# A change to a kernel

A Trainium2 kernel in raw Bass. Each change is traced through the code before it is run; then its result is given, and at the end why.

## The inputs

From the reference program:

~~~python
kernel_name = 'mk_conv_attn_hybrid_d4_conv_nhwc256_r4_5ef033'
~~~

The reference program's inputs, by name, type and shape:

~~~text
x: float32 [2, 16, 16, 64]
L0_conv_W_lk: float32 [64, 64]
L0_conv_W_rk: float32 [64, 64]
L0_conv_W_lv: float32 [64, 64]
L0_conv_W_rv: float32 [64, 64]
L0_conv_W_out: float32 [64, 64]
L0_conv_ln_agg_g: float32 [64]
L0_conv_ln_agg_b: float32 [64]
L0_conv_W1: float32 [64, 128]
L0_conv_b1: float32 [128]
L0_conv_W2: float32 [128, 64]
L0_conv_b2: float32 [64]
L0_conv_ln2_g: float32 [64]
L0_conv_ln2_b: float32 [64]
L1_conv_Wq: float32 [64, 64]
L1_conv_q_bias: float32 [64]
L1_conv_Wk: float32 [64, 64]
L1_conv_Wv: float32 [64, 64]
L1_conv_v_bias: float32 [64]
L1_conv_Wo: float32 [64, 64]
L1_conv_bo: float32 [64]
L2_attn_Wq: float32 [64, 512]
L2_attn_Wk: float32 [64, 512]
L2_attn_Wv: float32 [64, 512]
L2_attn_Wu: float32 [512, 64]
L2_attn_bu: float32 [64]
L2_ffn_Wr: float32 [64, 8]
L2_ffn_br: float32 [8]
L2_ffn_ln_g: float32 [8, 64]
L2_ffn_ln_b: float32 [8, 64]
L2_ffn_W1: float32 [8, 64, 256]
L2_ffn_b1: float32 [8, 256]
L2_ffn_W2: float32 [8, 256, 64]
L2_ffn_b2: float32 [8, 64]
L3_attn_norm_w: float32 [6, 64]
L3_attn_in_proj_w: float32 [6, 64, 256]
L3_attn_conv_w: float32 [6, 128, 4]
L3_attn_conv_b: float32 [6, 128]
L3_attn_x_proj_w: float32 [6, 128, 48]
L3_attn_dt_proj_w: float32 [6, 16, 128]
L3_attn_dt_proj_b: float32 [6, 128]
L3_attn_A_log: float32 [6, 128, 16]
L3_attn_D: float32 [6, 128]
L3_attn_out_proj_w: float32 [6, 128, 64]
L3_attn_norm_f_w: float32 [64]
L3_ffn_Wr: float32 [64, 8]
L3_ffn_br: float32 [8]
L3_ffn_W1: float32 [8, 64, 128]
L3_ffn_b1: float32 [8, 128]
L3_ffn_W2: float32 [8, 128, 64]
L3_ffn_b2: float32 [8, 64]
L3_ffn_gamma: float32 [64]
L3_ffn_beta: float32 [64]
~~~

## The kernel

This version passes the check below. Parts that the changes do not touch are left out, as marked.

~~~python
from contextlib import ExitStack
import numpy as np
import concourse.bass as bass
from concourse import mybir
F32 = mybir.dt.float32
BF16 = mybir.dt.bfloat16
ALU = mybir.AluOpType
ACT = mybir.ActivationFunctionType
AX = mybir.AxisListType
P = 128
B, GRID, D = 2, 16, 64
N = GRID * GRID
HALF = N // P
NG = HALF * B
H8 = 8
NE = 8
# ... lines 17 to 39 left out
    def of(self, tensor, name, rows=P):
        a, n = self.at[name]
        return tensor[0:rows, a:a + n]
CONST = Columns([("ident", P), ("heads", P), ("pairs", P), ("rope", 4 * N),
                 ("fold", D), ("experts", 4 * P), ("before", NE * NE), ("pick", 32)])
W0 = Columns([("lk", P), ("lv", P), ("rk", P), ("rv", P), ("out", P), ("w1", P), ("w2", D), ("b1", 1)])
W1 = Columns([("q", P), ("qs", P), ("k", P), ("ks", P), ("v", P), ("o", 2 * D), ("qb", 1), ("qsb", 1)])
W2 = Columns([("q", 512), ("k", 512), ("v", 512), ("u", 4 * D)])
W3 = Columns([("wr", NE), ("w1", NE * HID2), ("w2", 2 * NE * D), ("b1", 2 * NE), ("g", NE), ("b", NE), ("b2", D)])
W5 = Columns([("wr", B * NE), ("w1", NE * P), ("w2", NE * D), ("b1", NE), ("b2", D)])
# ... lines 50 to 53 left out
def hybrid(nc, x, const, w0, w1, w2, w3, w5, wm, rows, out):
    ctx = ExitStack()
    with ctx:
# ... lines 57 to 59 left out
        routed = nc.dram_tensor("routed", (NE, 2 * N), F32, kind="Internal").ap()
        sems = {}
        def sem(name):
            if name not in sems:
                sems[name] = ctx.enter_context(nc.semaphore(name))
            return sems[name]
        cst = sb("cst", [P, CONST.size])
        w0t, w1t, w2t = sb("w0t", [P, W0.size]), sb("w1t", [P, W1.size]), sb("w2t", [P, W2.size])
        w3t, w5t = sb("w3t", [P, W3.size]), sb("w5t", [P, W5.size])
        wmt = [sb(f"wmt{k}", [P, WM.size]) for k in range(2)]
        rowt = sb("rowt", [P, ROWS.size])
        X = sb("X", [P, HALF, B, D])
        Y = sb("Y", [P, HALF, B, D])
        Z = sb("Z", [P, HALF, B, D])
        T2a = sb("T2a", [P, N])
        T2b = sb("T2b", [P, N])
        big = sb("big", [P, 6 * 4096])
        stats = sb("stats", [P, 9, NG, 6])
        mv = sb("mv", [P, 9, NG, 2])
        lnv = sb("lnv", [P, 9, NG])
        rstd = sb("rstd", [P, 9, NG])
        small = sb("small", [P, 512])
        b1e_t = sb("b1e", [P, 2 * NE])
        b1e = b1e_t[:]
        pick_b = sb("pick_b", [P, 32], BF16)
        PS = ctx.enter_context(nc.psum_tensor("PS", [P, 8, 512], F32))
        ident = CONST.of(cst, "ident")
        rope = CONST.of(cst, "rope").rearrange("p (t n) -> p t n", t=4)
        lane_mask = sb("lane_mask", [P, 4])
        edge_heads = (0, 5, 1, 4, 2, 7, 3, 6)
        def row(name):
            n = ROWS.at[name][1]
            return ROWS.of(rowt, name).unsqueeze(1).to_broadcast([P, NG, n])
        def groups(tm):
            return tm[:].rearrange("p a b c -> p (a b) c")
        Xg, Yg, Zg = groups(X), groups(Y), groups(Z)
# ... lines 96 to 116 left out
        PAIRS, HEADS = B * H8, 2 * B * H8
        T2 = (T2a, T2b)
# ... lines 119 to 126 left out
        oT = big[:, 14336:16384].rearrange("p (c b n) -> p c b n", c=4, b=B)
        hid = big[:, 0:8192].rearrange("p (e b n) -> p e b n", e=16, b=B)
        w1g = big[:, 8192:10240]
        yT = big[:, 10496:12544].rearrange("p (e n) -> p e n", e=4)
        wT = big[0:NE, 12544:13056]
        wide = big[:, 14336:16384].rearrange("p (e n) -> p e n", e=4)
# ... lines 133 to 148 left out
        sp_u, sp_m = PS[:, 7, 0:N], two("sp_m", [P, N])
        ht = two("ht", [P, N + 4])
        hs2 = two("hs2", [P, HALF, P])
        xds, stack = two("xds", [P, N]), two("stack", [P, N], BF16)
        rest = sb("rest", [64, N])
        wcv, alog, amat = two("wcv", [P, 2 * P]), two("alog", [P, DS]), two("amat", [P, DS])
        dmat = two("dmat", [P, P])
        ssq, msq, rms = two("ssq", [P, 2]), two("msq", [P, 2]), two("rms", [P, 2])
        hbias = two("hbias", [P, 1])
        half_t, power_t = sb("half_t", [P, 1]), sb("power_t", [P, 1])
        sqs = sb("sqs", [P, HALF, D])
        eps_t, eps2_t, zero_t, quad_t = sb("eps_t", [P, 1]), sb("eps2_t", [P, 1]), sb("zero_t", [P, 1]), sb("quad_t", [P, 8])
        da = [PS[:, 2 * t:2 * t + 2].rearrange("p c (s n) -> p (c s) n", n=N) for t in range(2)]
        BCv = PS[:, 4:6].rearrange("p c (s n) -> p (c s) n", n=N)
        yps, idle_ps = PS[:, 6, 0:N], PS[:, 6, N:2 * N]
        ups, xd = PS[:, 7, 0:N], PS[0:112, 7, 0:N]
        tr, zps, dtp = (PS[:, 7, N:2 * N] for _ in range(3))
        hidp = PS[:, 7, 0:P].rearrange("p (a c) -> p a c", a=HALF)
# ... lines 167 to 172 stand in the diff
        @block.sync
        def _(sp):
            xin = x.rearrange("b (a r) c d -> (r c) a b d", a=HALF)
            for a in range(HALF):
                sp.dma_start(X[:, a], xin[:, a]).then_inc(sem("ld_x"), 16)
            nid = CONST.at["rope"][0]
            sp.dma_start(cst[:, P:nid], const[:, P:nid]).then_inc(sem("ld_ident"), 16)
            sp.dma_start(w0t[:, 4 * P:], w0[:, 4 * P:]).then_inc(sem("ld_rows"), 16)
            sp.dma_start(rowt[:], rows.partition_broadcast(P)).then_inc(sem("ld_rows"), 16)
            sp.dma_start(cst[:, nid:], const[:, nid:]).then_inc(sem("ld_const"), 16)
            sp.dma_start(w1t[:], w1).then_inc(sem("ld_w1"), 16)
            sp.dma_start(w2t[:], w2).then_inc(sem("ld_w2"), 16)
            sp.dma_start(w3t[:], w3).then_inc(sem("ld_w3"), 16)
            for k in range(2):
                sp.dma_start(wmt[k][:], wm[k]).then_inc(sem(f"ld_wm{k}"), 16)
            sp.dma_start(w5t[:], w5).then_inc(sem("ld_w5"), 16)
# ... lines 189 to 197 stand in the diff
                    sp.wait_ge(sem("m_hid"), 2 * n - 2)
                    sp.dma_start(wmt[n % 2][:], wm[n]).then_inc(sem(f"ld_wm{n % 2}"), 16)
                sp.wait_ge(sem("m_xds"), u + 1)
                sp.dma_start(spill[b], xds[b][SG:DS + 2 * SG, :]).then_inc(sem("st_B"), 16)
                sp.wait_ge(sem("st_B"), 16 * (u + 1))
                for g in range(1, NSG):
                    rows_of = spill[b, SG * (g - 1):SG * g].rearrange("s n -> (s n)")
                    sp.dma_start(bsp[b][:, SG * (g - 1):SG * g].rearrange("p s n -> p (s n)"),
                                 rows_of.partition_broadcast(P)).then_inc(sem(f"ld_B{b}{g}"), 16)
                rows_of = spill[b, DS:DS + SG].rearrange("s n -> (s n)")
                sp.dma_start(csp[b][:].rearrange("p s n -> p (s n)"),
                             rows_of.partition_broadcast(P)).then_inc(sem(f"ld_C{b}"), 16)
            oview = out.rearrange("b (a r) c d -> (r c) a b d", a=HALF)
            for a in range(HALF):
                sp.wait_ge(sem("result"), a + 1)
                sp.dma_start(oview[:, a], Z[:, a]).then_inc(sem("stored"), 16)
            sp.wait_ge(sem("stored"), 16 * HALF)
        @block.tensor
        def _(pe):
# ... lines 217 to 221 left out
            def by_batch(dst, weights, src):
                for b in range(B):
                    r = slice(64 * b, 64 * b + 64)
                    last = pe.matmul(dst(b), weights(r), src[r], start=True, stop=True)
                return last
            def spare(bank, count):
                for _ in range(count):
                    pe.matmul(PS[:, bank, N:2 * N], ident, CONST.of(cst, "rope")[:, 0:N], start=True, stop=True)
            to_T2(X, PS[:, 0, 0:N], "ld_x", 16 * (HALF + 1), "turned")
# ... lines 231 to 240 left out
            for i, c in enumerate(strips):
# ... lines 242 to 247 left out
            spare(7, 2)
# ... lines 249 to 251 left out
            for i, c in enumerate(strips):
# ... lines 253 to 273 left out
            spare(7, 4)
            to_T2(Y, PS[:, 2, 0:N], "ln_out", 1, "turned")
            pe.wait_ge(sem("turned_sb"), 2)
            by_batch(lambda b: PS[:, 5 + b, 0:N], lambda r: W0.of(w0t, "w1")[r], T2b).then_inc(sem("f0_h"), 1)
# ... lines 278 to 281 left out
                    last = pe.matmul(PS[:, 4, g * D:(g + 1) * D], mlp_hid[:, b, a * P:(a + 1) * P],
                                     W0.of(w0t, "w2"), start=True, stop=True)
            last.then_inc(sem("f0_y"), 1)
            spare(7, 4)
            to_T2(X, PS[:, 3, 0:N], "ln_out", 2, "turned")
            spare(7, 1)
            pe.wait_ge(sem("g_stats"), 1)
            pe.matmul(PS[:, 6, 0:2], CONST.of(cst, "pairs"), mv[:, 8, 0, 0:2], start=True, stop=True).then_inc(
                sem("g_pair"), 1)
            spare(7, 3)
            pe.wait_ge(sem("g_x"), 1)
            pe.wait_ge(sem("ld_w1"), 16)
            for t, name in enumerate(("q", "qs", "k", "ks")):
                last = pe.matmul(PS[:, t // 2, (t % 2) * N:(t % 2 + 1) * N], W1.of(w1t, name), T2a[:],
                                 start=True, stop=True)
                if t % 2:
                    last.then_inc(sem("r_proj"), 1)
            for a in range(HALF):
# ... lines 300 to 306 stand in the diff
                if p == 1:
                    pe.wait_ge(sem("r_vs"), 3)
                b = p // 4
                pair = edge_heads[2 * (p % 4):2 * (p % 4) + 2]
                pe.wait_ge(sem("r_qm"), max(h % 4 for h in pair) + 1)
                for a in range(2):
                    for t, h in enumerate(pair):
                        r = slice(64 * b + 32 * (h // 4), 64 * b + 32 * (h // 4) + 32)
                        one = pe.matmul(PS[:, 2 * (p % 2) + t, a * N:(a + 1) * N], qm[r, h % 4, a * P:(a + 1) * P],
                                        roped[r, 1], start=True, stop=True)
                        if a == 1:
                            one.then_inc(sem("h_score"), 1)
            def r_values(p):
                b = p // 4
                for m in range(2):
                    for t, h in enumerate(edge_heads[2 * (p % 4):2 * (p % 4) + 2]):
                        j = 32 * (h % 4)
                        last = pe.matmul(PS[j:j + 32, 4 + b, (h // 4) * N:(h // 4 + 1) * N], vpad[:, m, b, h],
                                         probsT[:, (2 * p + t) % 4, m], start=(m == 0), stop=(m == 1))
                return last
            wo = W1.of(w1t, "o").rearrange("p (g c) -> p g c", g=2)
            wu = W2.of(w2t, "u").rearrange("p (c e) -> p c e", c=4)
            def edge_out(b):
                pe.wait_ge(sem("r_oT"), b + 1)
                for a in range(HALF):
                    for g in range(2):
                        last = pe.matmul(PS[:, 4 + b, a * D:(a + 1) * D], opad[:, 2 * b + g, a * P:(a + 1) * P],
                                         wo[:, g], start=(g == 0), stop=(g == 1))
                last.then_inc(sem("r_out"), 1)
            def wide_out(b):
# ... lines 337 to 345 stand in the diff
                    last = pe.transpose(PS[:, 4 + b, N + a * P:N + (a + 1) * P], hs2[b][:, a], ident)
                last.then_inc(sem("turned"), 1)
            def project_qk(b, half):
                for c in range(2):
                    for t, name in enumerate(("q", "k")):
                        r = slice(64 * t, 64 * t + 64)
                        last = pe.matmul(PS[:, 2 * half + t, c * N:(c + 1) * N],
                                         W2.of(w2t, name)[r, (2 * half + c) * P:(2 * half + c + 1) * P], T2[b][r],
                                         start=True, stop=True)
                last.then_inc(sem("a_proj"), 1)
            def project_v(b, a):
                r = slice(64 * a, 64 * a + 64)
                pe.matmul(PS[:, 4 + b], T2[b][r, a * P:(a + 1) * P], W2.of(w2t, "v")[r],
                          start=True, stop=True).then_inc(sem("a_v"), 1)
            def a_scores(p):
                b, c = divmod(p, 4)
                if c < 2:
                    pe.wait_ge(sem("a_q"), 2 * b + c + 1)
# ... lines 364 to 371 left out
            def a_values(p):
# ... lines 373 to 375 left out
                if p >= 1:
                    pe.wait_ge(sem("a_oT"), p)
                for m in range(2):
                    for t in range(2):
                        h = 2 * c + t
                        last = pe.matmul(PS[64 * t:64 * t + 64, 4, (p % 2) * N:(p % 2 + 1) * N], v2[:, m, b, h * D:(h + 1) * D],
                                         probsT[:, (2 * p + t) % 4, m], start=(m == 0), stop=(m == 1))
                return last
            half = PAIRS // 2
            scores = lambda p: r_scores(p) if p < half else a_scores(p - half)
            values = lambda p: r_values(p) if p < half else a_values(p - half)
            for p in range(-1, PAIRS + 1):
                joint = {7: 0, 11: 1}.get(p)
                if joint is not None:
                    turn(joint)
                elif p + 1 < PAIRS:
                    if p >= 1:
# ... lines 393 to 403 stand in the diff
                        pe.wait_ge(sem("h_norm"), 2 * i + 2)
                        if i >= 2:
                            pe.wait_ge(sem("h_pT"), i - 1)
                        for a in range(2):
                            for m in range(2):
                                last = pe.transpose(PS[:, 6 + t, m * N + a * P:m * N + (a + 1) * P],
                                                    probs[:, t, a, m * P:(m + 1) * P], ident)
                        last.then_inc(sem("h_t"), 1)
                    if t == 0 and joint is not None:
                        pe.wait_ge(sem("ld_w2"), 16)
                        pe.wait_ge(sem("turned_sb"), 3 + joint)
                        pe.wait_ge(sem("h_exp"), 4 * p)
                        project_qk(joint, 0)
                    if t == 0 and p >= 1:
                        pe.wait_ge(sem("h_pT"), 2 * p)
                        values(p - 1).then_inc(sem("h_av"), 1)
                    if t == 0 and joint is not None:
                        project_v(joint, 0)
                if joint is not None:
                    pe.wait_ge(sem("h_exp"), 4 * p + 4)
                    project_qk(joint, 1)
# ... lines 425 to 440 stand in the diff
            for a in range(HALF):
                for b in range(B):
                    g = a * B + b
                    last = pe.matmul(PS[:, b, 32 + a * NE:32 + (a + 1) * NE], T2a[64 * b:64 * b + 64, a * P:(a + 1) * P],
                                     W3.of(w3t, "wr")[64 * b:64 * b + 64], start=True, stop=True)
            last.then_inc(sem("x_logit"), 1)
            pe.wait_ge(sem("turned_sb"), 6)
# ... lines 448 to 481 stand in the diff
            columns = [slice(b * N + a * P, b * N + (a + 1) * P) for a in range(HALF) for b in range(B)]
# ... lines 483 to 493 stand in the diff
                    last = pe.transpose(tr[:, a * P:(a + 1) * P], hs2[b][:, a], ident)
                last.then_inc(sem("m_tr"), 1)
            def prep_in(u, k, b, layers):
                pe.wait_ge(sem("m_ht"), u * 2 + 2)
                pe.wait_ge(sem("m_wc"), layers)
                pe.matmul(ups, wcv[k][:, 0:P], ht[b][:, 3:3 + N], start=True, stop=False)
                pe.matmul(ups, wcv[k][:, P:2 * P], ht[b][:, 1:1 + N], start=False, stop=True)
                pe.matmul(zps, WM.of(wmt[k], "inz", 64), ht[b][0:64, 3:3 + N], start=True, stop=True)\
                    .then_inc(sem("m_zp"), 1)
            def prep_x(u, k, b):
                pe.wait_ge(sem("m_uc"), u + 1)
                pe.wait_ge(sem("m_zs"), u + 1)
                pe.matmul(xd, WM.of(wmt[k], "xp"), uc[b][:], start=True, stop=True).then_inc(sem("m_xd"), 1)
            def prep_dt(u, k, b):
                pe.wait_ge(sem("m_xds"), u + 1)
                pe.matmul(dtp, WM.of(wmt[k], "dtw")[96:112], xds[b][96:112], start=True, stop=True).then_inc(sem("m_dtp"), 1)
            def spread_b(u, b):
# ... lines 511 to 528 left out
            def keep_awake(count):
                for _ in range(count):
                    pe.matmul(idle_ps, ident, CONST.of(cst, "rope")[:, 0:N], start=True, stop=True)
# ... lines 532 to 594 left out
            spare(1, 5)
# ... lines 596 to 601 left out
            for e in range(NE):
# ... lines 603 to 606 left out
                last = by_batch(lambda b: pair_of(y_bank[e // 2], e % 2)[:, b],
                                lambda r: W5.of(w5t, "w1")[r, e * P:(e + 1) * P], T2a)
# ... lines 609 to 617 left out
            spare(1, 1)
            pe.wait_ge(sem("y_ys"), 1)
            pe.wait_ge(sem("y_b2w"), 1)
            for a in range(HALF):
                last = pe.matmul(PS[:, 5, a * P:(a + 1) * P], T2b[:, a * P:(a + 1) * P], ident,
# ... lines 623 to 626 left out
        def _(v):
            seen = [0]
            def ln_mean(j, src):
                for g in range(NG):
                    v.bn_stats(stats[:, j, g], src[:, g]).then_inc(sem("ln_stats"), 1)
                for g in range(NG):
                    v.wait_ge(sem("ln_stats"), seen[0] + g + 1)
                    v.bn_aggr(mv[:, j, g], stats[:, j, g]).then_inc(sem("ln_aggr"), 1)
                seen[0] += NG
                v.wait_ge(sem("ln_aggr"), seen[0])
            def ln_scale(n, j, src, dst):
                v.wait_ge(sem("ln_rstd"), n)
                v.tensor_tensor(dst, src, rstd[:, j].unsqueeze(2).to_broadcast([P, NG, D]), ALU.mult)\
                    .then_inc(sem("ln_norm"), 1)
            def ln(n, j, src, dst, gain=None, shift=None):
                ln_mean(j, src)
                mean = mv[:, j, :, 0:1].to_broadcast([P, NG, D])
# ... lines 644 to 654 left out
            def chain(ins):
                steps[0] += 1
                ins.then_inc(sem("v_chain"), 1)
                v.wait_ge(sem("v_chain"), steps[0])
            v.wait_ge(sem("turned"), 1)
            v.tensor_copy(T2a[:], PS[:, 0, 0:N]).then_inc(sem("turned_sb"), 1)
            v.tensor_reduce(group_mask[:], ident.rearrange("p (k q) -> p k q", k=4), AX.X, ALU.add).then_inc(sem("consts0"), 1)
            v.wait_ge(sem("e_proj"), 2)
            v.wait_ge(sem("e_projs"), 1)
            for i, c in enumerate(strips):
# ... lines 665 to 670 left out
            chain(v.tensor_reduce(edge_max, PS[:, 3].rearrange("p (a q) -> p q a", a=GRID), AX.X, ALU.max))
# ... lines 672 to 674 left out
            for i in range(8):
# ... lines 676 to 679 left out
                if i == 6:
                    v.wait_ge(sem("tables"), 10)
                    v.reciprocal(edge_rate, edge_sum).then_inc(sem("tables"), 1)
            number = edge_num.rearrange("p (k n q) -> p n k q", k=4, n=2)
            rates = ratet.rearrange("p (n k q) -> p n k q", n=2, k=4)
            for i in range(4, 6):
                v.wait_ge(sem("e_ev"), i + 1)
                v.tensor_reduce(number[:, 1, i - 4], strip(ev, i).rearrange("p a q -> p q a"), AX.X, ALU.add)\
# ... lines 688 to 695 left out
            chain(v.tensor_tensor(Yg, Xg, PS[:, 1, 0:NG * D].rearrange("p (g c) -> p g c", g=NG), ALU.add))
# ... lines 697 to 699 left out
            v.tensor_copy(T2b[:], PS[:, 2, 0:N]).then_inc(sem("turned_sb"), 1)
            chain(v.tensor_tensor(Yg, Yg, row("b2"), ALU.add))
            v.wait_ge(sem("f0_y"), 1)
            chain(v.tensor_tensor(Xg, Yg, PS[:, 4, 0:NG * D].rearrange("p (g c) -> p g c", g=NG), ALU.add))
            ln(2, 1, Xg, Xg, "ln2_g", "ln2_b")
# ... lines 705 to 738 left out
            def half_mean(j, b):
                for a in range(HALF):
                    v.bn_stats(stats[:, j, a * B + b], X[:, a, b]).then_inc(sem("ln_stats"), 1)
# ... lines 742 to 745 left out
            def top(i):
                v.wait_ge(sem("h_score"), i + 1)
                v.tensor_reduce(rowmax[:, i], PS[:, i % 4].rearrange("p (a m) -> p a m", a=2), AX.X,
                                ALU.max, negate=True).then_inc(sem("h_max"), 1)
            def normalise(j):
                v.wait_ge(sem("h_exp"), 2 * j + 2)
                v.reciprocal(rowinv[:, j], rowsum[:, j]).then_inc(sem("h_inv"), 1)
# ... lines 753 to 759 left out
            def take_values(p):
                b, c = divmod(p, 4)
                v.wait_ge(sem("h_av"), PAIRS // 2 + p + 1)
                v.tensor_copy(oT[:, c, b], PS[:, 4, (p % 2) * N:(p % 2 + 1) * N]).then_inc(sem("a_oT"), 1)
            def edge_residual(b):
                v.wait_ge(sem("r_out"), b + 1)
                chain(v.tensor_tensor(X[:, :, b], X[:, :, b], PS[:, 4 + b, 0:2 * D].rearrange("p (a c) -> p a c", a=HALF),
                                      ALU.add))
                half_mean(2, b)
            def edge_scale(b):
                v.wait_ge(sem("ln_aggr"), seen[0])
                v.wait_ge(sem("ln_rstd"), 3 + b)
                for a in range(HALF):
                    g = a * B + b
                    last = v.tensor_scalar(hs2[b][:, a].rearrange("p (c e) -> p c e", c=2),
                                           X[:, a, b].unsqueeze(1).to_broadcast([P, 2, D]),
                                           mv[:, 2, g, 0:1], rstd[:, 2, g:g + 1], ALU.subtract, ALU.mult)
                last.then_inc(sem("ln_norm"), 1)
            def take_turned(b):
                v.wait_ge(sem("turned"), 4 + b)
                v.tensor_copy(T2[b][:], PS[:, 4 + b, N:2 * N]).then_inc(sem("turned_sb"), 1)
            def take_keys(b, half):
                v.wait_ge(sem("a_proj"), 2 * b + half + 1)
                v.tensor_copy(kT[:, 2 * half:2 * half + 2, b], PS[:, 2 * half + 1].rearrange("p (c n) -> p c n", c=2))\
                    .then_inc(sem("a_k"), 1)
            def take_v(b, a):
                v.wait_ge(sem("a_v"), 2 * b + a + 1)
                v.tensor_copy(v2[:, a, b], PS[:, 4 + b]).then_inc(sem("a_vs"), 1)
            def wide_bias(b):
                chain(v.tensor_tensor(X[:, :, b], X[:, :, b], ROWS.of(rowt, "bu").unsqueeze(1).to_broadcast([P, HALF, D]),
                                      ALU.add))
# ... lines 791 to 797 stand in the diff
                if joint is not None:
                    normalise(i - 1)
                    take_keys(joint, 0)
                    take_v(joint, 0)
                    take_keys(joint, 1)
                if i < HEADS:
                    top(i)
                if i == 0:
                    chain(v.tensor_tensor(Xg, Xg, row("bo"), ALU.add))
                if i >= 1 and joint is None:
                    normalise(i - 1)
                if i >= 4 and i % 2 == 0:
                    p = i // 2 - 2
                    if p in (3, 7):
                        take_edge_values(p // 4)
                    elif p >= PAIRS // 2:
                        take_values(p - PAIRS // 2)
                if i in (12, 20):
                    edge_residual(i // 8 - 1)
                if i in (14, 22):
                    edge_scale(i // 8 - 1)
                if i in (15, 23):
# ... lines 820 to 825 stand in the diff
                    wide_residual(0)
            take_values(PAIRS // 2 - 1)
            wide_bias(1)
            wide_residual(1)
            v.wait_ge(sem("ln_aggr"), seen[0])
            chain(v.tensor_tensor(Zg, Xg, mv[:, 3, :, 0:1].to_broadcast([P, NG, D]), ALU.subtract))
# ... lines 832 to 839 stand in the diff
            v.tensor_copy(T2b[:], PS[:, 3, 0:N]).then_inc(sem("turned_sb"), 1)
            per = lambda ap, n=NG: ap.rearrange("p (g e) -> p g e", g=n)
            def over(ap, n=NG):
                return ap.unsqueeze(2).to_broadcast([P, n, NE])
            def softmax_shift(dst, src, top, n):
                chain(v.tensor_reduce(top, per(src, n), AX.X, ALU.max))
                chain(v.tensor_tensor(per(dst, n), per(src, n), over(top, n), ALU.subtract))
            def top2(mask, p, n, gt, eq):
                sh = [P, n, NE, NE]
                mine = per(p, n).unsqueeze(3).to_broadcast(sh)
                other = per(p, n).unsqueeze(2).to_broadcast(sh)
                view = lambda t: t.rearrange("p (g e j) -> p g e j", g=n, e=NE)
                before = CONST.of(cst, "before").rearrange("p (e j) -> p e j", e=NE).unsqueeze(1).to_broadcast(sh)
                v.tensor_tensor(view(gt), other, mine, ALU.is_gt).then_inc(sem("consts0"), 1)
                chain(v.tensor_tensor(view(eq), other, mine, ALU.is_equal))
                chain(v.tensor_tensor(view(eq), view(eq), before, ALU.mult))
                chain(v.tensor_tensor(gt, gt, eq, ALU.add))
                chain(v.tensor_reduce(mask, view(gt), AX.X, ALU.add))
                chain(v.tensor_scalar(mask, mask, 1.5, None, ALU.is_lt))
            lg, pr, wts, msk = rt(0, 32), rt(32, 32), rt(64, 32), rt(96, 32)
            sc4, gt2, eq2 = rt(128, 4), rt(160, 256), rt(416, 256)
            v.wait_ge(sem("x_logit"), 1)
            for b in range(B):
                chain(v.tensor_tensor(lg.rearrange("p (a b e) -> p a b e", a=HALF, b=B)[:, :, b],
                                      PS[:, b, 32:48].rearrange("p (a e) -> p a e", a=HALF),
# ... lines 865 to 875 stand in the diff
            v.tensor_tensor(per(wts), per(wts), over(sc4), ALU.mult).then_inc(sem("x_w"), 1)
            v.wait_ge(sem("x_wT"), 1)
# ... lines 878 to 892 stand in the diff
            first = rstd[:, 8].rearrange("p (a b) -> p a b", b=B)[:, :, 0]
            v.tensor_tensor(hs2[0][:].rearrange("p a (c e) -> p a c e", c=2),
                            Y[:, :, 0].unsqueeze(2).to_broadcast([P, HALF, 2, D]),
                            first.unsqueeze(2).unsqueeze(3).to_broadcast([P, HALF, 2, D]), ALU.mult)\
                .then_inc(sem("m_hs"), 1)
            v.wait_ge(sem("m_hs"), 1)
            ln_scale(7, 5, Yg, Yg)
            v.wait_ge(sem("ln_norm"), 7)
            v.memset(PS[:, 0:4].rearrange("p c (s n) -> p (c s) n", n=N)[:, :, 0:1], 0.0).then_inc(sem("consts0"), 1)
            def prep_uc(u, k, b):
                v.wait_ge(sem("m_sig"), u * 2 + 1)
                v.wait_ge(sem("m_zs"), u + 1)
                v.scalar_tensor_tensor(uc[b][:], ups, WM.of(wmt[k], "cb"), sg[b][:, 0], ALU.add, ALU.mult)\
                    .then_inc(sem("m_uc"), 1)
            def gate(u, k, b):
                v.wait_ge(sem("m_y"), u + 1)
                v.wait_ge(sem("m_gz"), u + 1)
# ... lines 910 to 971 left out
            def final_square(b):
                chain(v.tensor_tensor(Z[:, :, b], Y[:, :, b], Y[:, :, b], ALU.mult))
                v.tensor_reduce(power[:, :, b], Z[:, :, b], AX.X, ALU.add).then_inc(sem("n_sum"), 1)
# ... lines 975 to 985 left out
            chain(v.tensor_tensor(Zg, hs2[0][:].rearrange("p a (b e) -> p (a b) e", b=B),
                                  small[:, 8:12].unsqueeze(2).to_broadcast([P, NG, D]), ALU.mult))
            chain(v.tensor_tensor(Xg, Xg, Zg, ALU.add))
            ln(8, 6, Xg, Yg)
            v.wait_ge(sem("turned"), 8)
            chain(v.tensor_reduce(small[:, 15:16], PS[:, 0, 0:N], AX.X, ALU.add))
            v.tensor_scalar(small[:, 16:17], small[:, 15:16], 1.0 / N, None, ALU.mult).then_inc(sem("y_mean"), 1)
            v.tensor_copy(T2a[:], PS[:, 0, 0:N]).then_inc(sem("turned_sb"), 1)
            lg, pr, wts, msk = (small[:, 32 + 16 * t:48 + 16 * t] for t in range(4))
            sc2, gt2, eq2 = small[:, 96:98], small[:, 128:256], small[:, 256:384]
            load, br = small[:, 100:108], ROWS.of(rowt, "br3")
            v.wait_ge(sem("y_logit"), 1)
            chain(v.tensor_tensor(per(lg, B), per(PS[:, 1, 0:B * NE], B),
                                  br.unsqueeze(1).to_broadcast([P, B, NE]), ALU.add))
            softmax_shift(lg, lg, sc2, B)
            v.sem_inc(sem("y_shift"), 1)
            v.wait_ge(sem("y_exp"), 1)
            chain(v.tensor_reduce(sc2, per(pr, B), AX.X, ALU.add))
            chain(v.reciprocal(sc2, sc2))
            chain(v.tensor_tensor(per(pr, B), per(pr, B), over(sc2, B), ALU.mult))
            chain(v.tensor_tensor(load, pr[:, 0:NE], pr[:, NE:2 * NE], ALU.add))
            chain(v.reciprocal(load, load))
            chain(v.tensor_scalar(load, load, CAPACITY / N, 1.0, ALU.mult, ALU.min))
            chain(v.tensor_tensor(per(lg, B), per(pr, B), load.unsqueeze(1).to_broadcast([P, B, NE]), ALU.mult))
            softmax_shift(lg, lg, sc2, B)
            v.sem_inc(sem("y_shift"), 1)
            v.wait_ge(sem("y_exp"), 2)
            chain(v.tensor_reduce(sc2, per(pr, B), AX.X, ALU.add))
            chain(v.reciprocal(sc2, sc2))
            chain(v.tensor_tensor(per(pr, B), per(pr, B), over(sc2, B), ALU.mult))
            softmax_shift(lg, pr, sc2, B)
            v.sem_inc(sem("y_shift"), 1)
            top2(msk, pr, B, gt2, eq2)
            v.wait_ge(sem("y_exp"), 3)
            chain(v.tensor_tensor(wts, wts, msk, ALU.mult))
            chain(v.tensor_reduce(sc2, per(wts, B), AX.X, ALU.add))
            chain(v.reciprocal(sc2, sc2))
            chain(v.tensor_tensor(per(wts, B), per(wts, B), over(sc2, B), ALU.mult))
# ... lines 1024 to 1027 left out
            chain(v.tensor_tensor(per(lg[0:NE], B), per(wts[0:NE], B),
                                  ident[0:NE, 0:NE].unsqueeze(1).to_broadcast([NE, B, NE]), ALU.mult))
            chain(v.tensor_reduce(sc2[0:NE], per(lg[0:NE], B), AX.X, ALU.add))
# ... lines 1031 to 1034 left out
            chain(v.tensor_tensor(Xg, Xg, row("beta"), ALU.add))
            v.wait_ge(sem("y_y"), 1)
            v.tensor_copy(T2b[:], PS[:, 4, 0:N]).then_inc(sem("y_ys"), 1)
            v.wait_ge(sem("y_out"), 1)
            chain(v.tensor_tensor(Yg, Yg, PS[:, 5, 0:NG * D].rearrange("p (g c) -> p g c", g=NG), ALU.add))
            ln(9, 7, Yg, Zg, "gamma")
            v.wait_ge(sem("ln_norm"), 9)
            for a in range(HALF):
                v.tensor_tensor(half_tm(Z, a), half_tm(Z, a), half_tm(X, a), ALU.add).then_inc(sem("result"), 1)
        @block.scalar
        def _(act):
            act.dma_start(cst[:, 0:P], const[:, 0:P]).then_inc(sem("ld_x"), 16)
# ... lines 1047 to 1049 left out
            def root(n, j, aggr, twice=None):
                act.wait_ge(sem("ln_aggr"), aggr * NG)
# ... lines 1052 to 1071 left out
            act.activation(mlp_hid, PS[:, 5:7, 0:N], ACT.Relu, bias=W0.of(w0t, "b1"))\
# ... lines 1073 to 1078 left out
            def exponentials(i):
# ... lines 1080 to 1082 left out
                for a in range(2):
                    act.activation(probs[:, i % 2, a], PS[:, i % 4, a * N:(a + 1) * N], ACT.Exp,
                                   bias=rowmax[:, i, a:a + 1], accum_out=rowsum[:, i, a:a + 1]).then_inc(sem("h_exp"), 1)
# ... lines 1086 to 1094 left out
            def edge_root(b):
                act.wait_ge(sem("ln_aggr"), 2 * NG + HALF * (b + 1))
# ... lines 1097 to 1101 left out
            act.activation(alog[0][:], WM.of(wmt[0], "alog"), ACT.Exp).then_inc(sem("m_alog"), 1)
            for i in range(HEADS + 1):
                joint = {16: 0, 24: 1}.get(i)
                if joint is not None:
                    take_queries(joint, 0)
                    take_probs(i - 1)
                    take_queries(joint, 1)
                if i < HEADS:
                    exponentials(i)
                if i >= 1 and joint is None:
                    take_probs(i - 1)
                if i in (13, 21):
                    edge_root(i // 8 - 1)
            root(5, 3, 4)
            root(6, 4, 4, twice=3)
            act.wait_ge(sem("x_shift"), 1)
            act.activation(rt(32, 32), rt(0, 32), ACT.Exp).then_inc(sem("x_exp"), 1)
            act.preload_act_table_set("gelu_and_others")
# ... lines 1120 to 1126 stand in the diff
            act.preload_act_table_set("exp_and_others")
            def prep_norm(u, k, b, ready=None):
                if ready is None:
                    act.wait_ge(sem("m_res"), u + -1)
                else:
                    act.wait_ge(sem(ready[0]), ready[1])
                for a in range(HALF):
                    act.activation(sqs[:, a], Y[:, a, b], ACT.Square, scale=D ** -0.5,
                                   accum_out=ssq[b][:, a:a + 1]).then_inc(sem("m_ssq"), 1)
            def prep_ht(u, k, b):
                act.wait_ge(sem("m_tr"), u + 1)
                for c in range(2):
                    rows_ = slice(64 * c, 64 * c + 64)
                    act.activation(ht[b][rows_, 3 + c:3 + c + N], tr[rows_], ACT.Copy,
                                   scale=WM.of(wmt[k], "norm")[rows_]).then_inc(sem("m_ht"), 1)
            def prep_sig(u, k, b):
                act.wait_ge(sem("m_zp"), u + 1)
                for s, src in enumerate((ups, zps)):
# ... lines 1145 to 1155 left out
            def prep_softplus(u, k, b):
# ... lines 1157 to 1163 left out
                for q, (kq, bq, _) in enumerate(quadratics()):
# ... lines 1165 to 1222 left out
            for n, dst in enumerate((spr, spr, swt)):
                act.wait_ge(sem("y_shift"), n + 1)
                act.activation(dst, slg, ACT.Exp).then_inc(sem("y_exp"), 1)
            for e in range(NE):
                act.wait_ge(sem("y_h"), e // 2 + 1)
                act.activation(hid5[:, e], pair_of(y_bank[e // 2], e % 2), ACT.Gelu,
                               bias=W5.of(w5t, "b1")[:, e:e + 1]).then_inc(sem("y_gelu"), 1)
# ... lines 1230 to 1232 left out
        def _(pool):
            for q, (_, bq, cq) in enumerate(quadratics()):
# ... lines 1235 to 1242 left out
            lanes = CONST.of(cst, "heads").rearrange("p (g k e) -> p g k e", g=4, k=4)[:, :, :, 0]
# ... lines 1244 to 1249 left out
            heads = CONST.of(cst, "heads").rearrange("p (h e) -> p h e", h=16)[:, :, 0]
# ... lines 1251 to 1254 left out
            for i, c in enumerate(strips):
# ... lines 1256 to 1264 left out
            for n, size in enumerate((128, 64)):
# ... lines 1266 to 1274 left out
            for i in range(6, 8):
# ... lines 1276 to 1278 left out
                for n, size in enumerate((256, 128, 64)):
# ... lines 1280 to 1288 left out
            pool.tensor_copy(pick_b[:], CONST.of(cst, "pick")).then_inc(sem("consts0"), 1)
# ... lines 1290 to 1295 left out
            pool.wait_ge(sem("ld_w3"), 16)
            for e in range(NE):
                pool.tensor_scalar(w1g[:, e * HID2:(e + 1) * HID2], W3.of(w3t, "w1")[:, e * HID2:(e + 1) * HID2],
                                   W3.of(w3t, "g")[:, e:e + 1], None, ALU.mult).then_inc(sem("x_w1g"), 1)
# ... lines 1300 to 1381 left out
            pool.wait_ge(sem("ln_aggr"), 5 * NG)
            pool.tensor_scalar(lnv[:, 8], mv[:, 5, :, 1], 1.0 + EPS, EPS * EPS, ALU.mult, ALU.add).then_inc(sem("u0_rate"), 1)
            pool.wait_ge(sem("u0_rate"), 1)
            pool.tensor_tensor(rstd[:, 8], lnv[:, 8], power_t[:].to_broadcast([P, NG]), ALU.pow).then_inc(sem("u0_rate"), 1)
# ... lines 1386 to 1395 left out
def constants():
    c = np.zeros((P, CONST.size), np.float32)
    part = lambda name, rows=P: CONST.of(c, name, rows)
# ... lines 1399 to 1407 left out
    part("fold")[:] = np.concatenate([np.eye(D), np.eye(D)])
# ... lines 1409 to 1420 left out
def packed(columns, parts):
    out = np.zeros((P, columns.size), np.float32)
    for name, value in parts.items():
        value = np.asarray(value, np.float32)
        columns.of(out, name, value.shape[0])[:] = value
    return out
def laid_out(i):
    col = lambda a: np.asarray(a).reshape(-1, 1)
    w0 = packed(W0, {**{n: diagonal(i["L0_conv_W_" + n]) for n in ("lk", "lv", "rk", "rv", "out")},
                     "w1": twice(i["L0_conv_W1"]), "w2": i["L0_conv_W2"], "b1": col(i["L0_conv_b1"])})
# ... lines 1431 to 1437 left out
    w1 = packed(W1, {"q": diagonal(wq), "qs": diagonal(wq[:, swap]), "k": diagonal(wk), "ks": diagonal(wk[:, swap]),
# ... lines 1439 to 1443 left out
    w3 = packed(W3, {"wr": twice(i["L2_ffn_Wr"]), "w1": twice(flat(i["L2_ffn_W1"])),
                     "w2": flat(np.asarray(i["L2_ffn_W2"]).reshape(2 * NE, P, D)),
                     "b1": np.asarray(i["L2_ffn_b1"]).reshape(2 * NE, P).T,
                     "g": twice(np.asarray(i["L2_ffn_ln_g"]).T), "b": twice(np.asarray(i["L2_ffn_ln_b"]).T),
                     "b2": i["L2_ffn_b2"]})
    w5 = packed(W5, {"wr": diagonal(np.asarray(i["L3_ffn_Wr"])), "w1": twice(flat(i["L3_ffn_W1"])),
                     "w2": flat(i["L3_ffn_W2"]), "b1": np.asarray(i["L3_ffn_b1"]).T, "b2": i["L3_ffn_b2"]})
# ... lines 1451 to 1468 left out
    return {"x": np.ascontiguousarray(i["x"]), "const": constants(), "w0": w0, "w1": w1, "w2": w2, "w3": w3,
# ... lines 1470 to 1480 left out
~~~

## The check

Each version is built for the chip and then run in the instruction-level simulator with its race detector on. The run must end, and the outputs must be finite and agree with the reference within bounds. A version can fail by a data race, a semaphore race, a deadlock, NaN or inf, wrong values, a read of memory that it has not written, or a refusal by the build. The simulator fills memory that was never written with NaN and refuses most reads of bytes that still belong to an earlier tile.

## Change 1, to the kernel above

~~~diff
--- before.py
+++ after.py
@@ -167,6 +167,8 @@
         def pair_of(bank, c):
             at = bank + 2 * (c // 2)
             return PS[:, at:at + 2, (c % 2) * N:(c % 2 + 1) * N]
+        def hidden_of(e):
+            return pair_of(2, e - 4) if e in (4, 5) else pair_of(4, e if e < 4 else (e - 6) % 4)
         def layer_loaded(eng, i, s):
             eng.wait_ge(sem(f"ld_wm{(s // 2) % 2}"), i * 16 + 16 * (s // 4 + 1))
         block = ctx.enter_context(nc.Block())
@@ -189,9 +191,11 @@
             sp.wait_ge(sem("x_wTs"), 1)
             sp.dma_start(routed, wT).then_inc(sem("x_routed"), 16)
             sp.wait_ge(sem("x_routed"), 16)
-            for e in range(NE):
-                sp.dma_start(wide[64 * (e % 2):64 * (e % 2) + 64, e // 2], routed[e].partition_broadcast(64))\
-                    .then_inc(sem(f"x_wide{e // 4}"), 16)
+            by_pair = routed.rearrange("(j r) n -> r j n", r=2)
+            for n in range(2):
+                for r in range(2):
+                    sp.dma_start(wide[64 * r:64 * r + 64, 2 * n:2 * n + 2], by_pair[r, 2 * n:2 * n + 2].partition_broadcast(64))\
+                        .then_inc(sem(f"x_wide{n}"), 16)
             for u in range(UNITS):
                 n, b = u // 2 + 1, u % 2
                 if b == 1 and 2 <= n < NL:
@@ -300,7 +304,14 @@
                 last = pe.matmul(PS[:, 2, a * P:(a + 1) * P], T2a[:, a * P:(a + 1) * P], W1.of(w1t, "v"),
                                  start=True, stop=True)
             last.then_inc(sem("r_v"), 1)
-            spare(7, 3)
+            w1raw = W3.of(w3t, "w1")
+            def bias_columns(few):
+                for e in few:
+                    last = pe.matmul(PS[:, 5, e:e + 1], w1raw[0:64, e * P:(e + 1) * P],
+                                     W3.of(w3t, "b")[0:64, e // 2:e // 2 + 1], start=True, stop=True)
+                return last
+            pe.wait_ge(sem("ld_w3"), 16)
+            bias_columns(range(NE))
             def r_scores(p):
                 if p == 0:
                     pe.wait_ge(sem("r_rope"), 2)
@@ -337,9 +348,14 @@
                 pe.wait_ge(sem("a_oT"), 4 * b + 4)
                 for a in range(HALF):
                     for c in range(4):
-                        last = pe.matmul(PS[:, 5 * (1 - b), a * D:(a + 1) * D], oT[:, c, b, a * P:(a + 1) * P],
+                        last = pe.matmul(PS[:, 5, a * D:(a + 1) * D], oT[:, c, b, a * P:(a + 1) * P],
                                          wu[:, c], start=(c == 0), stop=(c == 3))
                 last.then_inc(sem("a_out"), 1)
+            def wide_part(b, c):
+                pe.wait_ge(sem("a_oT"), 4 * b + c + 1)
+                for a in range(HALF):
+                    last = pe.matmul(PS[:, a, 0:D], oT[:, c, b, a * P:(a + 1) * P], wu[:, c], start=(c == 0), stop=(c == 3))
+                return last
             def turn(b):
                 pe.wait_ge(sem("ln_norm"), 3 + b)
                 for a in range(HALF):
@@ -393,11 +409,16 @@
                         pe.wait_ge(sem("h_exp"), 4 * p)
                     scores(p + 1)
                     if p == 0:
-                        spare(4, 5)
+                        bias_columns(range(NE, 2 * NE)).then_inc(sem("x_b1"), 1)
+                        spare(4, 2)
                 if p in (5, 9):
                     edge_out(p // 4 - 1)
                 if p == 13:
                     wide_out(0)
+                if p == PAIRS - 1:
+                    pe.wait_ge(sem("h_exp"), 4 * p)
+                    for c in range(2):
+                        wide_part(1, c)
                 for t in range(2):
                     i = 2 * p + t
                     if 0 <= p < PAIRS:
@@ -425,16 +446,9 @@
                     scores(p + 1)
                     pe.wait_ge(sem("a_vs"), 2 * joint + 1)
                     project_v(joint, 1)
-            wide_out(1)
-            pe.wait_ge(sem("ld_w3"), 16)
-            w1raw = W3.of(w3t, "w1")
-            def bias_columns(few):
-                for e in few:
-                    last = pe.matmul(PS[:, 6, e:e + 1], w1raw[0:64, e * P:(e + 1) * P],
-                                     W3.of(w3t, "b")[0:64, e // 2:e // 2 + 1], start=True, stop=True)
-                return last
-            bias_columns(range(2 * NE)).then_inc(sem("x_b1"), 1)
-            spare(1, 1)
+            wide_part(1, 2)
+            wide_part(1, 3).then_inc(sem("a_out"), 1)
+            spare(4, 5)
             to_T2(Y, PS[:, 2, 0:N], "ln_norm", 5, "turned")
             to_T2(Z, PS[:, 3, 0:N], "ln_norm", 6, "turned")
             pe.wait_ge(sem("turned_sb"), 5)
@@ -448,34 +462,36 @@
             pe.wait_ge(sem("x_w1g"), NE)
             w2x = W3.of(w3t, "w2").rearrange("p (e c) -> p e c", e=2 * NE)
             def expert_in(e):
-                if e == 2:
-                    pe.wait_ge(sem("x_b1s"), 1)
-                if e >= 4 and e % 2 == 0:
-                    pe.wait_ge(sem("x_gelu"), e - 2)
-                last = by_batch(lambda b: pair_of(4, e % 4)[:, b], lambda r: w1g[r, e * P:(e + 1) * P], T2b)
+                if e >= 6 and e % 2 == 0:
+                    pe.wait_ge(sem("x_gelu"), e - 4 if e < 10 else e - 2)
+                last = by_batch(lambda b: hidden_of(e)[:, b], lambda r: w1g[r, e * P:(e + 1) * P], T2b)
                 if e % 2:
                     last.then_inc(sem("x_h"), 1)
-            def expert_out(pair):
-                for ch in range(2):
+            def expert_out(pair, chunks=(0, 1)):
+                for ch in chunks:
                     for r in range(2):
                         e = (2 * pair + r) * 2 + ch
                         pe.wait_ge(sem("x_gelu"), 4 * pair + 3 + ch)
                         last = pe.matmul(PS[64 * r:64 * r + 64, pair], w2x[:, e],
                                          hid[:, e].rearrange("p b n -> p (b n)"), start=(ch == 0), stop=(ch == 1))
-                last.then_inc(sem("x_y"), 1)
-            for e in range(6):
+                if 1 in chunks:
+                    last.then_inc(sem("x_y"), 1)
+            for e in range(10):
+                expert_in(e)
+            expert_out(0)
+            for e in range(10, 12):
                 expert_in(e)
             pe.wait_ge(sem("x_w"), 1)
             for g in range(NG):
                 a, b = divmod(g, B)
                 last = pe.transpose(PS[0:NE, 3, b * N + a * P:b * N + (a + 1) * P], rt(64 + g * NE, NE), ident)
             last.then_inc(sem("x_wT"), 1)
-            for e in range(6, 8):
+            for e in range(12, 14):
                 expert_in(e)
-            for pair in range(2):
-                expert_out(pair)
-                for e in range(8 + 4 * pair, 12 + 4 * pair):
-                    expert_in(e)
+            expert_out(1, (0,))
+            for e in range(14, 16):
+                expert_in(e)
+            expert_out(1, (1,))
             expert_out(2)
             pe.wait_ge(sem("x_wTs"), 1)
             expert_out(3)
@@ -483,11 +499,12 @@
             for g in range(NG):
                 last = pe.matmul(PS[:, 4, g * D:(g + 1) * D], wT[:, columns[g]], W3.of(w3t, "b2", NE), start=True, stop=True)
             last.then_inc(sem("x_out"), 1)
-            pe.wait_ge(sem("x_yw"), 7)
-            for g in range(NG):
-                last = pe.matmul(PS[:, 5, g * D:(g + 1) * D], yT[:, 0, columns[g]], CONST.of(cst, "fold"),
-                                 start=True, stop=True)
-            last.then_inc(sem("x_out"), 1)
+            for n, t in enumerate((0, 3)):
+                pe.wait_ge(sem("x_yw"), 5 + n)
+                for g in range(NG):
+                    last = pe.matmul(PS[:, 5 + 2 * n, g * D:(g + 1) * D], yT[:, t, columns[g]], CONST.of(cst, "fold"),
+                                     start=True, stop=True)
+                last.then_inc(sem("x_out"), 1)
             def prep_transpose(u, k, b):
                 pe.wait_ge(sem("m_hs"), u + 1)
                 for a in range(HALF):
@@ -791,7 +808,8 @@
             def wide_residual(b):
                 v.wait_ge(sem("a_out"), b + 1)
                 chain(v.tensor_tensor(X[:, :, b], X[:, :, b],
-                                      PS[:, 5 * (1 - b), 0:2 * D].rearrange("p (a c) -> p a c", a=HALF), ALU.add))
+                                      PS[:, 0:2, 0:D] if b else PS[:, 5, 0:2 * D].rearrange("p (a c) -> p a c", a=HALF),
+                                      ALU.add))
                 half_mean(3, b)
             for i in range(HEADS + 1):
                 joint = {16: 0, 24: 1}.get(i)
@@ -820,6 +838,9 @@
                     take_turned(i // 8 - 1)
                 if i in (17, 25):
                     take_v(i // 8 - 2, 1)
+                if i == 3:
+                    v.wait_ge(sem("x_b1"), 1)
+                    v.tensor_tensor(b1e, W3.of(w3t, "b1"), PS[:, 5, 0:16], ALU.add).then_inc(sem("x_b1s"), 1)
                 if i == 28:
                     wide_bias(0)
                 if i == 30:
@@ -832,8 +853,6 @@
             ln_scale(5, 3, Zg, Yg)
             v.wait_ge(sem("ln_norm"), 5)
             ln_scale(6, 4, Zg, Zg)
-            v.wait_ge(sem("x_b1"), 1)
-            v.tensor_tensor(b1e, W3.of(w3t, "b1"), PS[:, 6, 0:16], ALU.add).then_inc(sem("x_b1s"), 1)
             v.wait_ge(sem("turned"), 6)
             v.tensor_copy(T2a[:], PS[:, 2, 0:N]).then_inc(sem("turned_sb"), 1)
             v.wait_ge(sem("turned"), 7)
@@ -865,11 +884,8 @@
                                       ROWS.of(rowt, "br2").unsqueeze(1).to_broadcast([P, HALF, NE]), ALU.add))
             softmax_shift(lg, lg, sc4, NG)
             v.sem_inc(sem("x_shift"), 1)
+            top2(msk, lg, NG, gt2, eq2)
             v.wait_ge(sem("x_exp"), 1)
-            chain(v.tensor_reduce(sc4, per(pr), AX.X, ALU.add))
-            chain(v.reciprocal(sc4, sc4))
-            chain(v.tensor_tensor(per(pr), per(pr), over(sc4), ALU.mult))
-            top2(msk, pr, NG, gt2, eq2)
             chain(v.tensor_tensor(wts, msk, pr, ALU.mult))
             chain(v.tensor_reduce(sc4, per(wts), AX.X, ALU.add))
             chain(v.reciprocal(sc4, sc4))
@@ -878,15 +894,15 @@
             v.tensor_copy(wT, PS[0:NE, 3]).then_inc(sem("x_wTs"), 1)
             for pair in range(4):
                 if pair % 2 == 0:
-                    v.wait_ge(sem(f"x_wide{pair // 2}"), 64)
+                    v.wait_ge(sem(f"x_wide{pair // 2}"), 32)
                 v.wait_ge(sem("x_y"), pair + 1)
                 v.tensor_tensor(yT[:, pair], wide[:, pair], PS[:, pair], ALU.mult).then_inc(sem("x_yw"), 1)
-                if pair:
+                if pair in (1, 2):
                     v.wait_ge(sem("x_yw"), 2 * pair)
                     v.tensor_tensor(yT[:, 0], yT[:, 0], yT[:, pair], ALU.add).then_inc(sem("x_yw"), 1)
-            for n in range(2):
+            for n, bank in enumerate((4, 5, 7)):
                 v.wait_ge(sem("x_out"), n + 1)
-                chain(v.tensor_tensor(Xg, Xg, PS[:, 4 + n, 0:NG * D].rearrange("p (g c) -> p g c", g=NG), ALU.add))
+                chain(v.tensor_tensor(Xg, Xg, PS[:, bank, 0:NG * D].rearrange("p (g c) -> p g c", g=NG), ALU.add))
             ln_mean(5, Xg)
             chain(v.tensor_tensor(Yg, Xg, mv[:, 5, :, 0:1].to_broadcast([P, NG, D]), ALU.subtract))
             v.wait_ge(sem("u0_rate"), 2)
@@ -1120,7 +1136,7 @@
             act.wait_ge(sem("x_b1s"), 1)
             for e in range(2 * NE):
                 act.wait_ge(sem("x_h"), e // 2 + 1)
-                act.activation(hid[:, e], pair_of(4, e % 4), ACT.Gelu,
+                act.activation(hid[:, e], hidden_of(e), ACT.Gelu,
                                bias=b1e[:, e:e + 1]).then_inc(sem("x_gelu"), 1)
             act.preload_act_table_set("natural_log_exp_and_others")
             root(7, 5, 5)
~~~

### Trace

1. The hunks in order.
- `hidden_of(e)`: e=4,5 use banks 2,3; all others use pairs 4,5 or 6,7.
- SP: eight broadcasts into `wide` become four; `x_wide{n}`.
- PE: `spare(7, 3)` becomes a wait on `ld_w3` plus bias columns 0..7 in bank 5.
- PE: `wide_out` fixed to bank 5; new `wide_part` in banks 0 and 1, columns 0:64.
- PE loop: bias columns 8..15 and `x_b1` at p=0; `wide_part(1, 0..1)` at p=15; chunks 2 and 3 after the loop; `spare(4, 5)`.
- PE experts: new order, new `x_gelu` waits, no `x_b1s` wait, split `expert_out`.
- PE folds: `yT` 0 into bank 5, `yT` 3 into bank 7; `x_out` reaches 3.
- DVE: `wide_residual` source, `b1e` at i=3, `top2` on `lg`, softmax division removed, `x_wide` 32, `x_yw` schedule, three adds.
- ACT: Gelu reads `hidden_of(e)`.

2. Broadcasts. `by_pair` is [2, 4, 512]. The slice `by_pair[r, 2n:2n+2]` is [2, 512], broadcast to [64, 2, 512]; the destination `wide[64r:64r+64, 2n:2n+2]` has the same shape. Row j*2+r lands at half r, slot j, as `e % 2`, `e // 2` did: e=5 goes to r=1, j=2. Each semaphore receives 2*16 = 32, and DVE waits for 32, the full total, so partial completions of the two DMAs cannot satisfy it early. `wide` shares columns 14336:16384 with `oT`; the last `oT` reads are PE's `wide_part(1, 3)`, before `x_wT` in PE order, hence before `x_wTs` and `x_routed`.

3. Early bias columns. Does anyone still use bank 5? The Relu read of banks 5 and 6 fed `f0_y`, long past. Columns 0..7 are single start/stop groups, and clearing bits leaves data in place, so columns 8..15 at p=0 do not spoil them. DVE at i=3 waits `x_b1` 1 and reads columns 0:16. The last of the 16 matmuls carries the increment, and MATMULs complete in order according to the Trainium skill's tensor-engine page. `w3t` is covered by PE's `ld_w3` wait.

4. Who overwrites bank 5 next? `r_values(p)` uses bank 4 for p=0..3 and bank 5 from p=4, issued at PE p=5. Before that, `scores(6)` waits for `h_exp` 20, meaning head 9's exponent, which needs `top(9)`. DVE issues that after i=3. `edge_out(0)` at p=5 is in bank 4. The bias read is closed by that chain. DVE's wait at i=3 follows `top(3)`, which needs only `scores(1)`; PE issues the bias columns immediately afterwards, so no cycle.

5. `wide_part` at p=15. Heads 28 and 29 were in banks 0 and 1; `h_exp` 60 covers heads 0..29, and their max reads precede exp. Heads 30, 31 are in banks 2,3. Chunk 0 waits `a_oT` 5 and chunk 1 waits 6. `take_values(5)` runs at DVE i=30 after `h_av` 14, which `values(13)` gave at PE p=14. `top(30)` needs `scores(15)`, also p=14. Nothing DVE needs there lies after the new wait. The first such suspicion of deadlock ends here.

6. Accumulation across the gap. Between chunks 1 and 2, PE writes banks 6, 7 (transposes) and bank 4 (values 14, 15); at p=16 no scores are issued. Banks 0 and 1 keep their bits. Chunk 3 waits `a_oT` 8 and raises `a_out` to 2; DVE waits 2 and reads `PS[:, 0:2, 0:D]`, [P, 2, 64], matching X. `spare(4, 5)` writes bank 4 columns 256:512, last read by `take_values(7)`, which is exactly `a_oT` 8. The logit matmuls overlap columns 32:48 but wait `turned_sb` 5, after that residual.

7. Expert inputs. e=0..3 fill banks 4-7 with no `x_b1s` wait. The bias is no longer in bank 6, and bank 6/7 transposes were copied out before the values that waited on `h_pT`. e=4,5 fill banks 2,3; the T2a and T2b copies are finished by `turned_sb` 6. e=6 waits 2 (Gelu 0,1, banks 4,5). e=8 waits 4 (Gelu 2,3). e=10 waits 8 (Gelu 6,7). e=12 waits 10 (Gelu 8,9). e=14 waits 12 (Gelu 10,11). Each reuse matches its last reader, and since every pair of banks is read only after its odd `x_h`, ACT is always on another pair.

8. `expert_out(0)` now precedes the `x_w` wait. May it write bank 0 while DVE reads logits? It waits `x_gelu` 3. ACT reaches Gelu only after `act.wait_ge(sem("x_shift"), 1)`, and DVE raises that after both chained logit reads. The order holds transitively, for bank 1 too.

9. Bank 3 transposes follow expert 10's wait of 8, so Gelu 5 has left banks 2,3. `expert_out(3)` still waits `x_wTs`. `expert_out(2)` waits 11 and 12. The split pair 1 starts with chunk 0, sees only banks 4,5 written between, finishes with chunk 1, and raises `x_y` once. `x_h` needed by each wait was already issued: wait 8 needs 4 of 5, wait 10 needs 5 of 6, wait 12 needs 6 of 7, wait 16 needs 8.

10. Routing. `top2(msk, lg, ...)` ranks shifted logits; exp and a positive division preserve that order. ACT and DVE both only read `lg` at once; DVE writes 96:128 and 160:672, ACT writes 32:64, disjoint. Weights are `msk*pr` divided by their sum, so the removed common factor cancels. Rounding ties could differ, but that is rare. The definition of `rt` is left out; its offsets are unchanged.

11. Combination. `x_yw`: pair 0 gives 1; pair 1 gives 2, add 3; pair 2 gives 4, add 5; pair 3 gives 6. PE waits 5 for slot 0 and 6 for slot 3. Banks 4, 5, 7 are written after all 16 Gelus. `x_out` 1, 2, 3 match banks (4, 5, 7). The next bank 7 writer, `prep_transpose`, waits `m_hs`, raised after those adds.

12. Forecast: every inspected count and reuse closes. The riskiest new access is `expert_out(0)` into bank 0 ahead of `x_w`, closed by ACT's `x_shift` wait before any Gelu. Residual risk lies in the left-out lines and the two-dimensional `partition_broadcast`. A pass is expected.

Verdict before the run: it passes the check (chance of passing: 88 in 100).

### Result

The version passed the check. It also gave the right result on a Trainium2 chip.

## Why change 1 passed

A near version failed with a data race:

~~~text
PsumBankConflict: PSUM bank conflict (core 0): DVE READ(PS) and the earlier PE WRITE(PS) both use PSUM bank 6, partitions 0-31, and nothing orders them: the earlier instruction is PE instruction #481 and engine DVE is only synchronized with PE instructions through #474.
Prior Instruction I-846 :  PE Matmult out=[dt.float32@PS_set+3328:[[4096, 128], [1, 256]]] in=[dt.float32@cst_set+384:[[2080, 128], [1, 256]], dt.float32@cst_set:[[2080, 128], [1, 128]]] start_tensor_calc=True stop_tensor_calc=True tile_size=(128, 128) tile_position=(0, 0) 
[cut]
~~~

From that version to this one:

~~~diff
--- before.py
+++ after.py
@@ -503,5 +503,5 @@
                 pe.wait_ge(sem("x_yw"), 5 + n)
                 for g in range(NG):
-                    last = pe.matmul(PS[:, 5 + n, g * D:(g + 1) * D], yT[:, t, columns[g]], CONST.of(cst, "fold"),
+                    last = pe.matmul(PS[:, 5 + 2 * n, g * D:(g + 1) * D], yT[:, t, columns[g]], CONST.of(cst, "fold"),
                                      start=True, stop=True)
                 last.then_inc(sem("x_out"), 1)
@@ -901,7 +901,7 @@
                     v.wait_ge(sem("x_yw"), 2 * pair)
                     v.tensor_tensor(yT[:, 0], yT[:, 0], yT[:, pair], ALU.add).then_inc(sem("x_yw"), 1)
-            for n in range(3):
+            for n, bank in enumerate((4, 5, 7)):
                 v.wait_ge(sem("x_out"), n + 1)
-                chain(v.tensor_tensor(Xg, Xg, PS[:, 4 + n, 0:NG * D].rearrange("p (g c) -> p g c", g=NG), ALU.add))
+                chain(v.tensor_tensor(Xg, Xg, PS[:, bank, 0:NG * D].rearrange("p (g c) -> p g c", g=NG), ALU.add))
             ln_mean(5, Xg)
             chain(v.tensor_tensor(Yg, Xg, mv[:, 5, :, 0:1].to_broadcast([P, NG, D]), ALU.subtract))
~~~

The place most likely to break was the new second fold product, the third product that DVE adds to the residual. The code sends `yT` slot 0 to bank 5 and slot 3 to `PS[:, 5 + 2 * n, ...]`, bank 7, and DVE reads it through `for n, bank in enumerate((4, 5, 7))`.

The near version used bank 6 for it. Its message names a PE write at PS offset 3328 = 6*512 + 256, 256 columns, with operands at `cst` 384 (`rope`) and 0 (`ident`). That is the shape of the filler matmul `pe.matmul(idle_ps, ident, ...)`, where `idle_ps` is `PS[:, 6, N:2 * N]`; likely `keep_awake`, whose call is left out. DVE was ordered only through PE #474, likely the last fold matmul with `x_out`, while the filler was #481. Different columns do not help: the PSUM page says two engines collide on a bank and 32-partition quadrant, and the message applies that rule.

In bank 7 the next printed writer is `tr` in `prep_transpose`, behind `pe.wait_ge(sem("m_hs"), u + 1)`. DVE raises the first `m_hs` after the three chained adds. The filler still lands in bank 6, which DVE's residual adds no longer read. The kernel before the change used only banks 4 (the `b2` product) and 5 (the one fold) for these residual adds.

The trace in hindsight. The forecast was right. Step 11 decided it for the bank used: "The next bank 7 writer, `prep_transpose`, waits `m_hs`" holds in the printed lines. The trace never considered the filler into `idle_ps`, so it did not see why bank 7 works where bank 6 fails, and step 12 ranked `expert_out(0)` as the main risk instead. The recounts in steps 4, 5, 7, 9 and 11 hold: `h_exp` 20, `h_av` 14, `x_gelu` 2, 4, 8, 10, 12, and `x_yw` 5 and 6. Step 10 rested partly on the left-out `rt` and a guess about rounding ties. The pass settles that these inputs agree and that the two-dimensional `partition_broadcast` builds.

To carry over. When a result moves to another PSUM bank, list every later TensorE write to that bank, fillers with unused output included, and find the wait that holds each behind the reader; disjoint columns in the same quadrants do not protect it.
